# A change to a kernel

A Trainium2 kernel in raw Bass. Each change is traced through the code before it is run; then its result is given, and at the end why.

## The reference

~~~python
import numpy as np
import jax
import jax.numpy as jnp
def _softmax(x, axis=-1):
    return jax.nn.softmax(x, axis=axis)
def _gelu(x):
    return jax.nn.gelu(x, approximate=True)
def _silu(x):
    return jax.nn.silu(x)
def _sigmoid(x):
    return jax.nn.sigmoid(x)
def _layernorm(x, axis=-1, eps=1e-05):
    m = jnp.mean(x, axis=axis, keepdims=True)
    v = jnp.var(x, axis=axis, keepdims=True)
    return (x - m) / jnp.sqrt(v + eps)
def _scatter_add(tgt, idx, src, axis=0):
    return tgt.at[idx].add(src)
def _segment_sum(src, seg, n):
    return jax.ops.segment_sum(src, seg, n)
kernel_name = 'mk_cond_resid_d2_seqx_r4_64bf8c'
def setup_inputs(seed: int=0):
    np.random.seed(seed)
    _w = jnp.asarray
    def _rec_inputs():
        import jax
        import jax.numpy as jnp
        _rk = jax.random.key(seed)
        x = -0.0003929 + 0.9999 * jax.random.normal(jax.random.fold_in(_rk, 1), (16, 256, 512), jnp.float32)
        _lenS = 256 - jax.random.randint(jax.random.fold_in(_rk, 7), (16,), 0, max(1, 256 // 4) + 1, jnp.int32)
        _lenS2 = 256 - jax.random.randint(jax.random.fold_in(_rk, 8), (16,), 0, max(1, 256 // 4) + 1, jnp.int32)
        cond_2048 = 0.00782532 + 1.00527 * jax.random.normal(jax.random.fold_in(_rk, 11), (16, 512), jnp.float32)
        return (x, cond_2048)
    x, cond_2048 = _rec_inputs()
    def _L0_cond_setup():
        import jax, jax.numpy as jnp
        import numpy as np
        HEADS = 16
        EPS = 1e-06
        def _rms_norm(x, g):
            xf = x.astype(jnp.float32)
            y = xf * jax.lax.rsqrt(jnp.mean(xf * xf, axis=-1, keepdims=True) + EPS)
            return y.astype(x.dtype) * g
        key = jax.random.key(seed)
        ks = jax.random.split(key, 6)
        b, n, dim, emb_dim = (4, 512, 512, 512)
        d_head = dim // HEADS
        return {'x': jax.random.normal(ks[0], (b, n, dim), jnp.float32), 'emb': jax.random.normal(ks[1], (b, 1, emb_dim), jnp.float32), 'W_emb': jax.random.normal(ks[2], (emb_dim, 2 * dim), jnp.float32) * emb_dim ** (-0.5), 'b_emb': jnp.zeros((2 * dim,), jnp.float32), 'g_norm': jnp.ones((dim,), jnp.float32), 'W_qkv': jax.random.normal(ks[3], (dim, 3 * dim), jnp.float32) * dim ** (-0.5), 'g_q': jnp.ones((d_head,), jnp.float32), 'g_k': jnp.ones((d_head,), jnp.float32), 'W_out': jax.random.normal(ks[4], (dim, dim), jnp.float32) * dim ** (-0.5)}
    _L0_cond_all = _L0_cond_setup()
    _L0_cond_in = {k: v for k, v in _L0_cond_all.items() if k in ('W_emb', 'b_emb', 'g_norm', 'W_qkv', 'g_q', 'g_k', 'W_out')}
    del _L0_cond_all
    def _L1_cond_setup():
        import jax, jax.numpy as jnp
        import numpy as np
        B, T, D = (16, 128, 512)
        key = jax.random.key(seed)
        k0, k1, k2, k3 = jax.random.split(key, 4)
        scale = 1.0 / np.sqrt(D)
        return {'initial_state': jax.random.normal(k0, (B, D), jnp.float32), 'inputs': jax.random.normal(k1, (B, T, D), jnp.float32), 'W_ih': jax.random.normal(k2, (D, 3 * D), jnp.float32) * scale, 'W_hh': jax.random.normal(k3, (D, 3 * D), jnp.float32) * scale, 'b_ih': jnp.zeros((3 * D,), jnp.float32), 'b_hh': jnp.zeros((3 * D,), jnp.float32)}
    _L1_cond_all = _L1_cond_setup()
    _L1_cond_in = {k: v for k, v in _L1_cond_all.items() if k in ('W_ih', 'W_hh', 'b_ih', 'b_hh')}
    del _L1_cond_all
    return {'x': x, 'cond_2048': cond_2048, 'L0_cond_W_emb': _L0_cond_in['W_emb'], 'L0_cond_b_emb': _L0_cond_in['b_emb'], 'L0_cond_g_norm': _L0_cond_in['g_norm'], 'L0_cond_W_qkv': _L0_cond_in['W_qkv'], 'L0_cond_g_q': _L0_cond_in['g_q'], 'L0_cond_g_k': _L0_cond_in['g_k'], 'L0_cond_W_out': _L0_cond_in['W_out'], 'L1_cond_W_ih': _L1_cond_in['W_ih'], 'L1_cond_W_hh': _L1_cond_in['W_hh'], 'L1_cond_b_ih': _L1_cond_in['b_ih'], 'L1_cond_b_hh': _L1_cond_in['b_hh']}
def reference(x, cond_2048, L0_cond_W_emb, L0_cond_b_emb, L0_cond_g_norm, L0_cond_W_qkv, L0_cond_g_q, L0_cond_g_k, L0_cond_W_out, L1_cond_W_ih, L1_cond_W_hh, L1_cond_b_ih, L1_cond_b_hh):
    import jax
    import jax.numpy as jnp
    def _L0_cond_ref(x, emb, W_emb, b_emb, g_norm, W_qkv, g_q, g_k, W_out):
        import jax, jax.numpy as jnp
        import numpy as np
        HEADS = 16
        EPS = 1e-06
        def _rms_norm(x, g):
            xf = x.astype(jnp.float32)
            y = xf * jax.lax.rsqrt(jnp.mean(xf * xf, axis=-1, keepdims=True) + EPS)
            return y.astype(x.dtype) * g
        b, n, dim = x.shape
        h = HEADS
        d = dim // h
        scale_shift = emb @ W_emb + b_emb
        scale, shift = jnp.split(scale_shift, 2, axis=-1)
        xn = _rms_norm(x, g_norm) * (1.0 + scale) + shift
        qkv = xn @ W_qkv
        qkv = qkv.reshape(b, n, 3, h, d)
        q, k, v = jnp.moveaxis(qkv, 2, 0)
        q = jnp.swapaxes(q, 1, 2)
        k = jnp.swapaxes(k, 1, 2)
        v = jnp.swapaxes(v, 1, 2)
        q = _rms_norm(q, g_q)
        k = _rms_norm(k, g_k)
        logits = jnp.einsum('bhqd,bhkd->bhqk', q, k) * d ** (-0.5)
        attn = jax.nn.softmax(logits, axis=-1)
        o = jnp.einsum('bhqk,bhkd->bhqd', attn, v)
        o = jnp.swapaxes(o, 1, 2).reshape(b, n, dim)
        return o + o @ W_out
    def _L1_cond_ref(initial_state, inputs, W_ih, W_hh, b_ih, b_hh):
        import jax, jax.numpy as jnp
        import numpy as np
        B, T, D = (16, 128, 512)
        def cell(h, x):
            gi = x @ W_ih + b_ih
            gh = h @ W_hh + b_hh
            i_r, i_z, i_n = jnp.split(gi, 3, axis=-1)
            h_r, h_z, h_n = jnp.split(gh, 3, axis=-1)
            r = jax.nn.sigmoid(i_r + h_r)
            z = jax.nn.sigmoid(i_z + h_z)
            n = jnp.tanh(i_n + r * h_n)
            h_new = (1.0 - z) * n + z * h
            return (h_new, h_new)
        xs = jnp.swapaxes(inputs, 0, 1)
        _, hs = jax.lax.scan(cell, initial_state, xs)
        return jnp.swapaxes(hs, 0, 1)
    x = x + _L0_cond_ref(x, cond_2048[:, None, :], L0_cond_W_emb, L0_cond_b_emb, L0_cond_g_norm, L0_cond_W_qkv, L0_cond_g_q, L0_cond_g_k, L0_cond_W_out)
    x = x + _L1_cond_ref(cond_2048, x, L1_cond_W_ih, L1_cond_W_hh, L1_cond_b_ih, L1_cond_b_hh)
    return x
_drawn_inputs = setup_inputs
def setup_inputs(seed=0):
    import zlib
    import numpy as np
    out = dict(_drawn_inputs(seed))
    spreads = {'L0_cond_b_emb': (0.0, 0.1),
     'L0_cond_g_norm': (1.0, 0.2),
     'L0_cond_g_q': (1.0, 0.6),
     'L0_cond_g_k': (1.0, 0.6),
     'L1_cond_b_ih': (0.0, 0.311),
     'L1_cond_b_hh': (0.0, 0.499)}
    factors = {}
    for name, (base, spread) in spreads.items():
        noise = np.random.default_rng([zlib.crc32(name.encode()), seed]).standard_normal(out[name].shape)
        drawn = base * np.exp(spread * noise) if base else spread * noise
        out[name] = jnp.asarray(drawn.astype(out[name].dtype))
    for name, factor in factors.items():
        out[name] = (out[name] * factor).astype(out[name].dtype)
    return out
~~~

## The kernel

This version passes the check below. Parts that the changes do not touch are left out, as marked.

~~~python
from contextlib import ExitStack
import concourse.bass as bass
from concourse import mybir
F32 = mybir.dt.float32
F32R = mybir.dt.float32r
BF16 = mybir.dt.bfloat16
ALU = mybir.AluOpType
ACT = mybir.ActivationFunctionType
AXX = mybir.AxisListType.X
NB = 16
T = 256
D = 512
NH = 16
DH = 32
KC = 4
ST = 8
NT = T // ST
EPS = 1e-6
ADDR = 16512
class Sem:
    def __init__(self, handle):
        self.h = handle
        self.n = 0
    def up(self, k):
        self.n += k
        return (self, self.n)
class Queues:
    def __init__(self):
        self.q = {}
    def put(self, engine, fn, waits, sem, k):
        tok = sem.up(k) if sem is not None else None
        self.q.setdefault(engine, []).append((list(waits), fn, sem, k))
        return tok
    def emit(self, engine, eng):
        reached = {}
        for waits, fn, sem, k in self.q.get(engine, []):
            for tok in waits:
                if tok is None:
                    continue
                s, v = tok
                if reached.get(id(s), 0) < v:
                    eng.wait_ge(s.h, v)
                    reached[id(s)] = v
            ins = fn(eng)
            if sem is not None:
                ins.then_inc(sem.h, k)
def cond_resid_kernel(nc, x, cond, W_emb, b_emb, g_norm, W_qkv, g_q, g_k, W_out, W_ih, W_hh, b_ih, b_hh, out):
    gscr = nc.dram_tensor("gscr", [NT, 128, 3 * D], F32, kind="Internal").ap()
    xscr = nc.dram_tensor("xscr", [NB, T, D], F32, kind="Internal").ap()
    with ExitStack() as ctx:
        def sem(name):
            return Sem(ctx.enter_context(nc.semaphore(name)))
        Q = Queues()
        def pe(fn, *waits, inc=None):
            return Q.put("pe", fn, waits, inc, 1)
        def dve(fn, *waits, inc=None):
            return Q.put("dve", fn, waits, inc, 1)
        def act(fn, *waits, inc=None):
            return Q.put("act", fn, waits, inc, 1)
        before = [None]
        def pool(fn, *waits, inc):
            before[0] = Q.put("pool", fn, [before[0], *waits], inc, 1)
            return before[0]
        def dma(dst, src, *waits, inc):
            return Q.put("sp", lambda e: e.dma_start(dst, src), waits, inc, 16)
        arena = ctx.enter_context(nc.sbuf_tensor("arena", [128, 207 * 1024 // 4], F32))
        base = [ADDR]
        def sb(name, shape, dt=F32):
            n = 2 if dt == BF16 else 4
            for k in shape[1:]:
                n *= k
            h = nc.alloc_sbuf_tensor_at(name, shape, dt, offset=base[0])
            base[0] += (n + 31) // 32 * 32
            assert base[0] <= ADDR + 207 * 1024, name
            return h[:]
        ident = sb("ident", [128, 128])
# ... lines 77 to 95 left out
        bias = sb("bias", [128, 3 * D])
# ... lines 97 to 100 left out
        st = [(sb(f"kst{e}", [128, 4, 2, KC, 128], F32R), sb(f"qst{e}", [128, 4, 2, KC, 128], F32R)) for e in range(2)]
# ... lines 102 to 107 left out
        xl = sb("xl", [128, KC, T], F32R)
# ... lines 109 to 114 left out
        x1s = sb("x1s", [128, 2, D])
        V = sb("V", [128, 2, 2, D])
        sq = sb("sq", [128, 2, D])
        P = sb("P", [128, 2, 4, T])
        PT = sb("PT", [128, 4, 2, 128])
        base[0] = a_st
        wemb = sb("wemb", [128, KC, 2 * D])
        wstage = sb("wstage", [128, KC, 3 * D])
        cnat = sb("cnat", [NB, D])
        vnat = sb("vnat", [14, 128])
        assert base[0] <= a_kh
        base[0] = a_w
        whh = sb("whh", [128, KC, 3 * D])
        wih = sb("wih", [128, KC, 3 * D])
        assert base[0] <= a_st
        GI = sb("GI", [128, 2, ST, 4, 128])
        assert base[0] <= a_st + 2 * 16384
        base[0] = a_kh
        nat = sb("nat", [128, 2, 3 * D])
        x1T = sb("x1T", [128, 2, KC, 128])
        assert base[0] <= a_xf
        x1n = sb("x1n", [128, 2, D])
        assert base[0] <= a_xh
        outG = sb("outG", [128, 2, ST, 128])
        assert base[0] <= a_xb
        hG = sb("hG", [128, 2, 128])
        hT = sb("hT", [128, 128])
        bhn = sb("bhn", [128, 128])
        v_r, v_u, v_v, v_w, v_n, v_az, v_z, v_d = (sb(f"v{k}", [128, 128]) for k in range(8))
        assert base[0] <= a_xb + 8192
        bhh = outG.rearrange("p e s f -> p (e s f)")[:, 0:3 * D]
        ps = ctx.enter_context(nc.psum_tensor("ps", [128, 8, 512], F32))
        pS = [ps[:, 2 * e:2 * e + 2, :].rearrange("p a (j t) -> p (a j) t", t=T) for e in range(2)]
        pP = ps[:, 4:6, :].rearrange("p a (j k t) -> p (a j) k t", j=2, k=2)
        pO = [ps[:, 6, 128 * e:128 * e + 128] for e in range(2)]
        pR = [ps[:, 6, 256 + 128 * e:384 + 128 * e] for e in range(2)]
        pM = ps[:, 7, :]
        (s_lc, s_lwe, s_lw, s_lwo, s_x, s_xr, s_id, s_cT, s_cTs, s_ss, s_aff, s_ws, s_wi, s_ssx, s_rx, s_xs, s_xT, s_xn,
         s_xh, s_xlo, s_qkv, s_raw, s_sq, s_red, s_rq, s_nrm, s_qT, s_qTs, s_kTs, s_kst, s_qst, s_v, s_S, s_mx, s_ex, s_ri,
         s_rb, s_P, s_pa, s_pd, s_rT, s_pv, s_o, s_op, s_x1) = (
            sem(n) for n in ("s_lc s_lwe s_lw s_lwo s_x s_xr s_id s_cT s_cTs s_ss s_aff s_ws s_wi s_ssx s_rx s_xs s_xT s_xn "
                             "s_xh s_xlo s_qkv s_raw s_sq s_red s_rq s_nrm s_qT s_qTs s_kTs s_kst s_qst s_v s_S s_mx s_ex s_ri "
                             "s_rb s_P s_pa s_pd s_rT s_pv s_o s_op s_x1").split())
        s_xo = [sem("s_xo0"), sem("s_xo1")]
        xtok = {}
        def x_load(b):
            xtok["x"] = dma(xb, x[b].rearrange("(i p) d -> p i d", p=128), xtok.get("xT"), inc=s_x)
        x_load(0)
        dma(cnat, cond, inc=s_lc)
        dma(vnat[0:8, :], b_emb.rearrange("(c p) -> c p", p=128), inc=s_lc)
        dma(vnat[8:12, :], g_norm.rearrange("(c p) -> c p", p=128), inc=s_lc)
        for j in range(4):
            dma(vnat[12:13, 32 * j:32 * j + 32], g_q.rearrange("(o p) -> o p", o=1), inc=s_lc)
            t_cs = dma(vnat[13:14, 32 * j:32 * j + 32], g_k.rearrange("(o p) -> o p", o=1), inc=s_lc)
        t_we = dma(wemb, W_emb.rearrange("(c p) n -> p c n", p=128), inc=s_lwe)
# ... lines 170 to 176 left out
        def x_square(b):
            for i in range(2):
                r = sqn[0] % 2
                sqn[0] += 1
                xtok["ssx"] = act(lambda e, i=i, r=r: e.activation(sq[:, r, :], xb[:, i, :], ACT.Square,
                                                                   accum_out=ssx[:, i:i + 1]),
                                  xtok["x"], sqfree.get(r), xtok.get("rx"), inc=s_ssx)
                sqfree[r] = xtok["ssx"]
            t = pool(lambda e: e.tensor_scalar(msx, ssx, 1.0 / D, EPS, ALU.mult, ALU.add),
                     xtok["ssx"], xtok.get("rx"), inc=s_rx)
            xtok["rx"] = pool(lambda e: e.tensor_tensor(rx, msx, mh[:, 0:2], ALU.pow),
                              t, t_mh, xtok.get("xs"), inc=s_rx)
        def x_scale(b):
            for i in range(2):
                xtok["xs"] = dve(lambda e, i=i: e.tensor_scalar(xb[:, i, :], xb[:, i, :], rx[:, i:i + 1], None, ALU.mult),
                                 xtok["rx"], inc=s_xs)
        misc = {"free": []}
        def x_transpose(b, half):
            v = pM.rearrange("p (c t) -> p c t", c=2)
            waits = [xtok["xs"], t_id, *misc["free"]]
            for k in range(2):
                for i in range(2):
                    c = 2 * half + k
                    last = k == 1 and i == 1
                    tok = pe(lambda e, k=k, i=i, c=c: e.transpose(v[:, k, 128 * i:128 * i + 128],
                                                                  xb[:, i, 128 * c:128 * c + 128], ident),
                             *waits, inc=s_xT if last else None)
            if half:
                xtok["xT"] = tok
# ... lines 206 to 223 left out
        stok = {}
        used = {}
        def project(b, i, g):
            waits = [xtok["xn"], t_ws[g], *misc["free"]]
            m = slice(128 * i, 128 * i + 128)
            n = slice(g * D, (g + 1) * D)
            for c in range(KC):
                for k, (xp, wp) in enumerate(((xh, wqh), (xl, wqh), (xh, wql))):
                    tok = pe(lambda e, c=c, k=k, xp=xp, wp=wp: e.matmul(pM, xp[:, c, m], wp[:, c, n],
                                                                        start=(c == 0 and k == 0),
                                                                        stop=(c == KC - 1 and k == 2)),
                             *waits, inc=s_qkv if (c, k) == (KC - 1, 2) else None)
            xtok["qkv"] = tok
            if g == 2:
# ... lines 238 to 257 left out
        def normalize(b, i, g):
            r, t1, t5 = gtok[(b, i, g)]
            rv = raw[:, r, :].rearrange("p (h d) -> p h d", d=DH)
            t6 = dve(lambda e: e.tensor_tensor(rv, rv, rq[:, r, :].unsqueeze(2).to_broadcast([128, NH, DH]), ALU.mult),
                     t1, t5, inc=s_nrm)
            redfree[("n", r)] = t6
            gtok[(b, i, g)] = (r, t6)
        def turn(b, i, g):
            r, t6 = gtok.pop((b, i, g))
            v = pM.rearrange("p (c t) -> p c t", c=KC)
            waits = [t6, t_id, *misc["free"]]
            for c in range(KC):
                tok = pe(lambda e, c=c: e.transpose(v[:, c, :], raw[:, r, 128 * c:128 * c + 128], ident),
                         *waits, inc=s_qT if c == KC - 1 else None)
            rawfree[r] = tok
            if g == 0:
# ... lines 274 to 282 left out
        def stack(b, g):
            for r in range(4):
                src = ((qh, ql)[r // 2], (kh, kl)[r % 2])[g]
                for j in range(4):
                    t = dma(st[b % 2][1 - g][32 * r:32 * r + 32, j].bitcast(F32), src[32 * j:32 * j + 32].bitcast(F32), gtok[("t", g)],
                            used.get(("S", b - 2)), *t_pre, inc=(s_qst, s_kst)[g])
            stok["qk"[g]] = t
            ready.setdefault(b, []).append(t)
        NU = NB * 8
        at = {}
        def unit(U):
            return U // 8, U % 4, (U % 8) // 4
# ... lines 295 to 307 left out
        def a_exp(U):
            e2 = U % 2
            for j in range(4):
                tok = act(lambda e, j=j: e.activation(P[:, e2, j, :], pS[e2][:, j, :], ACT.Exp, bias=nmx[:, e2, j:j + 1],
                                                      accum_out=rsum[:, e2, j:j + 1]),
                          at[("mx", U)], at.get(("T", U - 2)), at.get(("ri", U - 2)), inc=s_ex if j == 3 else None)
            at[("ex", U)] = tok
            at[("ri", U)] = dve(lambda e: e.reciprocal(rinv[:, e2, :], rsum[:, e2, :]), tok, at.get(("rb", U - 2)), inc=s_ri)
            at[("rb", U)] = dve(lambda e: e.tensor_copy(rB[:, e2, :].rearrange("p (j d) -> p j d", j=4),
                                                        rinv[:, e2, :].unsqueeze(2).to_broadcast([128, 4, DH])),
                                at[("ri", U)], at.get(("rT", U - 2)), inc=s_rb)
# ... lines 319 to 330 left out
            at[("pd", U)] = dve(lambda e: e.tensor_copy(PT[:, 2:4, :, :], pP[:, 2:4, :, :]), at[("T", U)],
                                at.get(("pv", U - 1)), inc=s_pd)
            at[("rc", U)] = act(lambda e: e.copy(rTs[:, e2, :], pR[e2]), at[("rT", U)], at.get(("o", U - 2)), inc=s_pa)
        def a_out(U):
            b, c, i = unit(U)
            e2 = U % 2
            for k in range(2):
                for j in range(4):
                    h = 4 * c + j
                    tok = pe(lambda e, j=j, k=k, h=h: e.matmul(pO[e2][32 * j:32 * j + 32, :],
                                                               V[:, b % 2, k, 32 * h:32 * h + 32], PT[:, j, k, :],
                                                               start=(k == 0), stop=(k == 1)),
                             at[("rc", U)], at[("pd", U)], at.get(("o", U - 1)),
                             inc=s_pv if (j, k) == (3, 1) else None)
            at[("pv", U)] = tok
            if U % 8 == 7:
                used[("pv", b)] = tok
            at[("o", U)] = dve(lambda e: e.tensor_tensor(oT[:, b % 2, c, 128 * i:128 * i + 128], pO[e2], rTs[:, e2, :],
                                                         ALU.mult),
                               tok, at[("rc", U)], used.get(("op", b - 2, i)), inc=s_o)
        def r_load(b):
            xtok["r"] = dma(xres, x[b].rearrange("(i p) d -> p i d", p=128), used.get(("x1", b - 1)), inc=s_xr)
        def out_proj(b, i):
            waits = [at[("o", 8 * b + 4 * i + 3)], t_wi, *misc["free"]]
            for c in range(KC):
                tok = pe(lambda e, c=c: e.matmul(pM, oT[:, b % 2, c, 128 * i:128 * i + 128], wout[:, c, :],
                                                 start=(c == 0), stop=(c == KC - 1)),
                         *waits, inc=s_op if c == KC - 1 else None)
            used[("op", b, i)] = tok
            t = dve(lambda e: e.tensor_tensor(x1s[:, i, :], pM, xres[:, i, :], ALU.add), tok, xtok["r"],
                    used.get(("xo", i)), inc=s_x1)
            misc["free"] = [t]
            if i:
                used[("x1", b)] = t
            used[("xo", i)] = dma(xscr[b, 128 * i:128 * i + 128, :], x1s[:, i, :], t, inc=s_xo[i])
        x_square(0)
        x_scale(0)
        for c in range(KC):
            t_cT = pe(lambda e, c=c: e.transpose(pM[:, NB * c:NB * c + NB], cnat[:, 128 * c:128 * c + 128],
                                                 ident[0:NB, 0:NB]), t_cs, t_id)
        t_vT = pe(lambda e: e.transpose(pM[:, 128:142], vnat, ident[0:14, 0:14]), t_cs, inc=s_cT)
        t_vTs = dve(lambda e: e.tensor_copy(vT, pM[:, 128:142]), t_vT, inc=s_cTs)
        t_cTs = dve(lambda e: e.tensor_copy(condT, pM[:, 0:KC * NB].rearrange("p (c b) -> p c b", c=KC)),
                    t_vT, inc=s_cTs)
        pss = ps[:, 6, 0:2 * KC * NB].rearrange("p (m b) -> p m b", b=NB)
        for m in range(2 * KC):
            for c in range(KC):
                t_ss = pe(lambda e, m=m, c=c: e.matmul(pss[:, m, :], wemb[:, c, 128 * m:128 * m + 128], condT[:, c, :],
                                                       start=(c == 0), stop=(c == KC - 1)),
                          t_cTs, t_we, inc=s_ss if (m, c) == (2 * KC - 1, KC - 1) else None)
        t_a = dve(lambda e: e.tensor_tensor(Aff, pss[:, 0:KC, :], vT[:, 0:KC].unsqueeze(2).to_broadcast([128, KC, NB]),
                                            ALU.add), t_ss, t_vTs, inc=s_aff)
        dve(lambda e: e.tensor_tensor(Shf, pss[:, KC:2 * KC, :], vT[:, KC:2 * KC].unsqueeze(2).to_broadcast([128, KC, NB]),
                                      ALU.add), inc=s_aff)
        t_gq0 = dve(lambda e: e.tensor_scalar(gqs, vT[:, 12:13], float(DH) ** -0.5, None, ALU.mult), inc=s_aff)
        t_gq = dve(lambda e: e.tensor_tensor(gqs, gqs, vT[:, 13:14], ALU.mult), t_gq0, inc=s_aff)
        t_aff = dve(lambda e: e.scalar_tensor_tensor(out=Aff, in0=Aff, scalar=1.0,
                                                     in1=vT[:, 8:12].unsqueeze(2).to_broadcast([128, KC, NB]),
                                                     op0=ALU.add, op1=ALU.mult), t_a, inc=s_aff)
        misc["free"] = [t_cTs]
        t_ws = {}
# ... lines 392 to 424 left out
        def slots(b):
            n, m = b + 1, b + 2
            s = {k: [] for k in range(16)}
            def place(k, f, *a):
                s[k].append(lambda: f(*a))
            if m < NB:
                place(0, x_load, m)
            if n < NB:
                order = [(0, 1), (1, 1), (0, 0), (1, 0)]
                for k, (i, g) in enumerate(order):
                    place(2 * k + 2, normalize, n, i, g)
                    place(2 * k + 3, turn, n, i, g)
                    place(2 * k, project, n, i, g)
                place(5, stack, n, 1)
                place(9, stack, n, 0)
                place(8, project, n, 0, 2)
                place(10, project, n, 1, 2)
            if b:
                place(1, out_proj, b - 1, 1)
            place(3, r_load, b)
            place(11, out_proj, b, 0)
            if m < NB:
                place(6, x_square, m)
                place(10, x_scale, m)
                place(12, x_transpose, m, 0)
                place(14, x_transpose, m, 1)
            return s
        (s_bl, s_bb, s_bz, s_b0, s_bn, s_bias, s_lwh, s_lwi, s_1T, s_1c, s_g, s_gb, s_rn, s_z, s_tr, s_u, s_w, s_n, s_d,
         s_az, s_tz, s_h, s_hc, s_og) = (
            sem(n) for n in ("s_bl s_bb s_bz s_b0 s_bn s_bias s_lwh s_lwi s_1T s_1c s_g s_gb s_rn s_z s_tr s_u s_w s_n s_d "
                             "s_az s_tz s_h s_hc s_og").split())
        s_xl, s_st, s_gl, s_out = ([sem(f"{n}{e}") for e in range(2)] for n in ("s_xl", "s_st", "s_gl", "s_out"))
        bt = {}
        def b_init():
            t_E = [used[("S", NB - 2)], stok["k"], stok["q"], xtok["qkv"]]
            bt["wi"] = dma(wih, W_ih.rearrange("(c p) n -> p c n", p=128), *t_E, inc=s_lwi)
            for j in range(4):
                bt["wh"] = dma(whh[32 * j:32 * j + 32, :, :],
                               W_hh[128 * j:128 * j + 128, :].rearrange("(c f) n -> f c n", c=KC), *t_E, inc=s_lwh)
            dma(bias, b_ih.rearrange("(o n) -> o n", o=1).to_broadcast([128, 3 * D]), inc=s_bl)
            t_bl = dma(bhh, b_hh.rearrange("(o n) -> o n", o=1).to_broadcast([128, 3 * D]), *t_E, inc=s_bl)
            bt["bias"] = dve(lambda e: e.tensor_tensor(bias[:, 0:2 * D], bias[:, 0:2 * D], bhh[:, 0:2 * D], ALU.add),
                             t_bl, inc=s_bias)
            t_bz = pool(lambda e: e.memset(bhn, 0.0), *t_E, inc=s_bz)
            t_hz = pool(lambda e: e.memset(hG, 0.0), inc=s_bz)
            bt["gz"] = pool(lambda e: e.memset(GI, 0.0), inc=s_bz)
            for k in range(3):
                t_bb = dma(bhn[32 * k:32 * k + 4, :], b_hh[2 * D:3 * D].rearrange("(j f) -> j f", j=4), t_bz, inc=s_bb)
            for j in range(4):
                t_h0 = dma(hG[32 * j:32 * j + 16, 1, :], cond[:, 128 * j:128 * j + 128], t_hz, inc=s_b0)
            parts = [v_r, v_u, v_v]
            rest = [bhn, v_w, v_n]
            t = t_bb
            for k in range(3):
                pk = parts[k].bitcast(BF16)[:, 0:128]
                t = dve(lambda e, k=k, pk=pk: e.tensor_copy(pk, rest[k]), t, inc=s_bn)
                if k < 2:
                    t = dve(lambda e, k=k, pk=pk: e.tensor_tensor(rest[k + 1], rest[k], pk, ALU.subtract), t, inc=s_bn)
            t = dve(lambda e: e.memset(bsum, 0.0), t, inc=s_bn)
            t2 = dve(lambda e: e.memset(selb, 0.0), t, inc=s_bn)
            for k in range(3):
                pk = parts[k].bitcast(BF16)[:, 0:128]
                q = slice(32 * k, 32 * k + 32)
                dve(lambda e, q=q, pk=pk: e.tensor_copy(bsum[q, :], pk[q, :]), t2, inc=s_bn)
                bt["bn"] = dve(lambda e, q=q, k=k: e.tensor_copy(selb[q, :].rearrange("p (j m) -> p j m", j=4),
                                                                 ident[q, 32 * k:32 * k + 4].unsqueeze(2)
                                                                 .to_broadcast([32, 4, 32])), t2, inc=s_bn)
            bt[("hc", -1)] = dve(lambda e: e.transpose(hT, hG[:, 1, :]), t_h0, inc=s_hc)
            bt[("h", -1)] = t_h0
        a_scores(0)
        a_exp(0)
        for U in range(NU):
            b = U // 8
            s = slots(b)
            u = U % 8
            if U + 1 < NU:
                a_scores(U + 1)
            if U:
                a_out(U - 1)
            for f in s[2 * u]:
                f()
            a_turn(U)
            if U + 1 < NU:
                a_exp(U + 1)
            for f in s[2 * u + 1]:
                f()
            if U == 8 * (NB - 1) + 1:
                b_init()
        a_out(NU - 1)
        out_proj(NB - 1, 1)
        t_P = [at[("ex", NU - 1)], at[("pa", NU - 1)], at[("pd", NU - 1)], at[("o", NU - 1)]]
        F = [ps[:, 3, :], ps[:, 4, :], ps[:, 5, :]]
        ffree = {}
        gn = [0]
        x_v = xscr.rearrange("b (t s) d -> t s b d", s=ST)
        t_xo = [(s_xo[i], s_xo[i].n) for i in range(2)]
        def load_x1(tt):
            for s in range(ST):
                bt[("xl", tt)] = dma(x1n[16 * s:16 * s + 16, tt % 2, :], x_v[tt, s], t_xo[tt // (NT // 2)],
                                     bt.get(("1T", tt - 2)), inc=s_xl[tt % 2])
        def f_turn(tt):
            v = F[2].rearrange("p (c t) -> p c t", c=KC)
            for c in range(KC):
                tok = pe(lambda e, c=c: e.transpose(v[:, c, :], x1n[:, tt % 2, 128 * c:128 * c + 128], ident),
                         bt[("xl", tt)], bt.get(("1c", tt - 1)), *t_P, inc=s_1T if c == KC - 1 else None)
            bt[("1T", tt)] = tok
            bt[("1c", tt)] = act(lambda e: e.copy(x1T[:, tt % 2, :, :], v), tok, bt.get(("gi", tt - 2)), inc=s_1c)
            if tt + 2 < NT:
                load_x1(tt + 2)
        def f_gate(tt, g, h, c):
            if (h, c) == (0, 0):
                bt["gb"] = gn[0] % 2
                gn[0] += 1
            k = bt["gb"]
            last = (h, c) == (1, KC - 1)
            n = slice(256 * h, 256 * h + 256)
            tok = pe(lambda e: e.matmul(F[k][:, n], x1T[:, tt % 2, c, :], wih[:, c, g * D + 256 * h:g * D + 256 * h + 256],
                                        start=(c == 0), stop=(c == KC - 1)),
                     bt[("1c", tt)], bt["wi"], ffree.get(k), *t_P, inc=s_g if last else None)
            if last:
                t = dve(lambda e: e.tensor_tensor(nat[:, tt % 2, g * D:(g + 1) * D], F[k], bias[:, g * D:(g + 1) * D], ALU.add),
                        tok, bt["bias"], bt.get(("st", tt - 2)), inc=s_gb)
                ffree[k] = t
                if g == 2:
                    bt[("gi", tt)] = tok
                    bt[("st", tt)] = dma(gscr[tt], nat[:, tt % 2, :], t, inc=s_st[tt % 2])
                    if ("used", tt - 2) in bt or tt < 2:
                        load_g(tt)
        def load_g(tt):
            v = gscr[tt].rearrange("(s b) (g j f) -> j s b g f", s=ST, g=3, j=4)
            w = xscr.rearrange("b (t s) (j f) -> t j b s f", s=ST, j=4)
            waits = [bt["gz"], *bt.get(("used", tt - 2), [])]
            for j in range(4):
                dma(GI[32 * j:32 * j + 16, tt % 2, :, 3, :], w[tt, j], t_xo[tt // (NT // 2)], *waits, inc=s_gl[tt % 2])
            for j in range(4):
                for s in range(ST):
                    bt[("gl", tt)] = dma(GI[32 * j:32 * j + 16, tt % 2, s, 0:3, :], v[j, s], bt[("st", tt)], *waits,
                                         inc=s_gl[tt % 2])
        def inject(t):
            pe(lambda e: e.matmul(ps[:, 0, 0:128], ident, GI[:, (t // ST) % 2, t % ST, 0, :], start=True, stop=False,
                                  skip_group_check=True),
               bt[("gl", t // ST)], bt.get(("v", t - 1)), *(t_P if t == 0 else []))
            pe(lambda e: e.matmul(ps[:, 0, 128:256], selb, bsum, start=False, stop=False, skip_group_check=True), bt["bn"])
        whg = whh.rearrange("p c (g n) -> p c g n", g=3)
        def step(t, fill):
            tt, s = t // ST, t % ST
            e2 = tt % 2
            gi = GI[:, e2, s, :, :]
            hp, hn = hG[:, (t + 1) % 2, :], hG[:, t % 2, :]
            for c in range(KC):
                for j in range(4):
                    t_rn = pe(lambda e, c=c, j=j: e.matmul(ps[32 * j:32 * j + 32, 0, 0:256], hT[:, 32 * c:32 * c + 32],
                                                           whg[:, c, 0:3:2, 128 * j:128 * j + 128],
                                                           start=False, stop=(c == KC - 1), skip_group_check=True),
                              bt[("hc", t - 1)], bt["wh"], inc=s_rn if (c, j) == (KC - 1, 3) else None)
            for c in range(KC):
                for j in range(4):
                    t_zz = pe(lambda e, c=c, j=j: e.matmul(ps[32 * j:32 * j + 32, 1, 0:128], hT[:, 32 * c:32 * c + 32],
                                                           whg[:, c, 1, 128 * j:128 * j + 128],
                                                           start=(c == 0), stop=(c == KC - 1)),
                              bt.get(("az", t - 1)), inc=s_z if (c, j) == (KC - 1, 3) else None)
            bt[("tr", t)] = act(lambda e: e.activation(v_r, ps[:, 0, 0:128], ACT.Tanh, scale=0.5), t_rn, bt.get(("v", t - 1)),
                                inc=s_tr)
            bt[("v", t)] = dve(lambda e: e.scalar_tensor_tensor(out=v_v, in0=v_r, scalar=1.0, in1=ps[:, 0, 128:256],
                                                                op0=ALU.add, op1=ALU.mult), bt[("tr", t)], inc=s_u)
            t_w1 = dve(lambda e: e.scalar_tensor_tensor(out=v_w, in0=v_v, scalar=0.5, in1=gi[:, 2, :], op0=ALU.mult,
                                                        op1=ALU.add), bt[("v", t)], bt.get(("n", t - 1)), inc=s_w)
            bt[("n", t)] = act(lambda e: e.activation(v_n, v_w, ACT.Tanh), t_w1, bt.get(("h", t - 1)), inc=s_n)
            bt[("az", t)] = dve(lambda e: e.tensor_tensor(v_az, ps[:, 1, 0:128], gi[:, 1, :], ALU.add), t_zz,
                                bt.get(("tz", t - 1)), inc=s_az)
            bt[("tz", t)] = act(lambda e: e.activation(v_z, v_az, ACT.Tanh, scale=0.5), bt[("az", t)], inc=s_tz)
            t_d1 = dve(lambda e: e.tensor_tensor(v_d, hp, v_n, ALU.subtract), bt[("n", t)], bt[("h", t - 1)], inc=s_d)
            t_d2 = dve(lambda e: e.scalar_tensor_tensor(out=v_d, in0=v_z, scalar=1.0, in1=v_d, op0=ALU.add, op1=ALU.mult),
                       t_d1, bt[("tz", t)], inc=s_d)
            bt[("h", t)] = dve(lambda e: e.scalar_tensor_tensor(out=hn, in0=v_d, scalar=0.5, in1=v_n, op0=ALU.mult,
                                                                op1=ALU.add), t_d2, bt.get(("og", t - 2)), inc=s_h)
            if t < T - 1:
                bt[("hc", t)] = dve(lambda e: e.transpose(hT, hn), bt[("h", t)], t_zz, inc=s_hc)
            for f in fill:
                f()
            bt[("og", t)] = pool(lambda e: e.tensor_tensor(outG[:, e2, s, :], hn, gi[:, 3, :], ALU.add), bt[("h", t)],
                                 bt[("gl", tt)], bt["bias"], bt.get(("out", tt - 2)), inc=s_og)
            if s == ST - 1:
                o_v = out.rearrange("b (t s) (j f) -> t j b s f", s=ST, j=4)
                for j in range(4):
                    bt[("out", tt)] = dma(o_v[tt, j], outG[32 * j:32 * j + 16, e2, :, :], bt[("og", t)], inc=s_out[e2])
                bt[("used", tt)] = [bt[("og", t)], bt[("az", t)], bt[("h", t)]]
                if ("st", tt + 2) in bt:
                    load_g(tt + 2)
            if t < T - 1:
                inject(t + 1)
        def pieces(tt):
            p = [lambda g=g, h=h, c=c: f_gate(tt, g, h, c) for g in range(3) for h in range(2) for c in range(KC)]
            return [lambda: (f_turn(tt), p[0]())] + p[1:]
        load_x1(0)
        load_x1(1)
        for f in pieces(0):
            f()
        todo = [f for tt in range(1, NT) for f in pieces(tt)]
        done = 0
        inject(0)
        for t in range(T):
            n = 5 if done < 24 else 4 if done < 24 + 3 * t else 3
            step(t, todo[done:done + n])
            done = min(done + n, len(todo))
        assert done == len(todo)
        block = ctx.enter_context(nc.Block())
        @block.sync
        def _(eng):
            Q.emit("sp", eng)
            for z in (*s_out, *s_st, *s_xo):
                eng.wait_ge(z.h, z.n)
        @block.tensor
        def _(eng):
            Q.emit("pe", eng)
        @block.vector
        def _(eng):
            Q.emit("dve", eng)
        @block.scalar
        def _(eng):
            Q.emit("act", eng)
        @block.gpsimd
        def _(eng):
            Q.emit("pool", eng)
_INS = ['x', 'cond_2048', 'L0_cond_W_emb', 'L0_cond_b_emb', 'L0_cond_g_norm', 'L0_cond_W_qkv', 'L0_cond_g_q',
        'L0_cond_g_k', 'L0_cond_W_out', 'L1_cond_W_ih', 'L1_cond_W_hh', 'L1_cond_b_ih', 'L1_cond_b_hh']
_OUTS = [((16, 256, 512), 'float32')]
def kernel(**inputs):
# ... lines 653 to 658 left out
    for name in _INS:
        a = _np.ascontiguousarray(inputs[name])
        arrays[f"in_{name}_dram"] = a
        args.append(nc.dram_tensor(f"in_{name}_dram", a.shape, _mybir.dt.from_np(a.dtype), kind="ExternalInput").ap())
    for i, (shape, dtype) in enumerate(_OUTS):
        dt = _mybir.dt.from_np(_np.dtype(dtype))
        args.append(nc.dram_tensor(f"out_{i}_dram", shape, dt, kind="ExternalOutput").ap())
# ... lines 666 to 670 left out
~~~

## The check

Each version is built for the chip and then run in the instruction-level simulator with its race detector on. The run must end, and the outputs must be finite and agree with the reference within bounds. A version can fail by a data race, a semaphore race, a deadlock, NaN or inf, wrong values, a read of memory that it has not written, or a refusal by the build. The simulator fills memory that was never written with NaN and refuses most reads of bytes that still belong to an earlier tile. The race detector takes semaphore waits and drains, with what follows from them, as order. Queue order serves between TensorE's matmuls and transposes, except in the row-tile case below; on another engine it does not order a compute instruction's write after an earlier compute instruction's read, whatever the distance. It also counts as data races, when nothing orders them, two engines on one PSUM bank and 32-partition quadrant, reads included; two matmuls from different row tiles of one tiling mode into one bank and quadrant; and two Pool instructions in which different Q7 cores both read or both write the same 16 partitions, the cores being counted from each operand's start partition. A wait on an engine's compute instruction covers its earlier compute instructions. Most reads of SBUF or PSUM bytes last written under another tensor's name are refused, padding included.

## Change 1, to the kernel above

~~~diff
--- before.py
+++ after.py
@@ -45,8 +45,8 @@
             if sem is not None:
                 ins.then_inc(sem.h, k)
 def cond_resid_kernel(nc, x, cond, W_emb, b_emb, g_norm, W_qkv, g_q, g_k, W_out, W_ih, W_hh, b_ih, b_hh, out):
-    gscr = nc.dram_tensor("gscr", [NT, 128, 3 * D], F32, kind="Internal").ap()
-    xscr = nc.dram_tensor("xscr", [NB, T, D], F32, kind="Internal").ap()
+    gscr = nc.dram_tensor("gscr", [NT, 128, 4, 3, 128], F32, kind="Internal").ap()
+    xscr = nc.dram_tensor("xscr", [T, NB, D], F32, kind="Internal").ap()
     with ExitStack() as ctx:
         def sem(name):
             return Sem(ctx.enter_context(nc.semaphore(name)))
@@ -140,7 +140,7 @@
         hG = sb("hG", [128, 2, 128])
         hT = sb("hT", [128, 128])
         bhn = sb("bhn", [128, 128])
-        v_r, v_u, v_v, v_w, v_n, v_az, v_z, v_d = (sb(f"v{k}", [128, 128]) for k in range(8))
+        v_r, v_u, v_v, v_w, v_n, v_z, v_d = (sb(f"v{k}", [128, 128]) for k in range(7))
         assert base[0] <= a_xb + 8192
         bhh = outG.rearrange("p e s f -> p (e s f)")[:, 0:3 * D]
         ps = ctx.enter_context(nc.psum_tensor("ps", [128, 8, 512], F32))
@@ -362,7 +362,7 @@
             misc["free"] = [t]
             if i:
                 used[("x1", b)] = t
-            used[("xo", i)] = dma(xscr[b, 128 * i:128 * i + 128, :], x1s[:, i, :], t, inc=s_xo[i])
+            used[("xo", i)] = dma(xscr[128 * i:128 * i + 128, b, :], x1s[:, i, :], t, inc=s_xo[i])
         x_square(0)
         x_scale(0)
         for c in range(KC):
@@ -448,15 +448,82 @@
                 place(10, x_scale, m)
                 place(12, x_transpose, m, 0)
                 place(14, x_transpose, m, 1)
+            if n == NB:
+                place(2, b_init)
+                place(12, first_turn)
+                for g in range(3):
+                    place(13 + g, first_gate, g)
             return s
         (s_bl, s_bb, s_bz, s_b0, s_bn, s_bias, s_lwh, s_lwi, s_1T, s_1c, s_g, s_gb, s_rn, s_z, s_tr, s_u, s_w, s_n, s_d,
-         s_az, s_tz, s_h, s_hc, s_og) = (
+         s_tz, s_h, s_hc, s_og) = (
             sem(n) for n in ("s_bl s_bb s_bz s_b0 s_bn s_bias s_lwh s_lwi s_1T s_1c s_g s_gb s_rn s_z s_tr s_u s_w s_n s_d "
-                             "s_az s_tz s_h s_hc s_og").split())
+                             "s_tz s_h s_hc s_og").split())
         s_xl, s_st, s_gl, s_out = ([sem(f"{n}{e}") for e in range(2)] for n in ("s_xl", "s_st", "s_gl", "s_out"))
         bt = {}
+        t_P = []
+        F = [ps[:, 3, :], ps[:, 4, :], ps[:, 5, :]]
+        ffree = {}
+        gn = [0]
+        x_v = xscr.rearrange("(t s) b d -> t (s b) d", s=ST)
+        def t_xo(tt):
+            i = tt // (NT // 2)
+            return (s_xo[i], s_xo[i].n)
+        def load_x1(tt):
+            bt[("xl", tt)] = dma(x1n[:, tt % 2, :], x_v[tt], t_xo(tt), *bt["E"], bt.get(("1T", tt - 2)), inc=s_xl[tt % 2])
+        def f_turn(tt, bank=F[2], free=()):
+            v = bank.rearrange("p (c t) -> p c t", c=KC)
+            for c in range(KC):
+                tok = pe(lambda e, c=c: e.transpose(v[:, c, :], x1n[:, tt % 2, 128 * c:128 * c + 128], ident),
+                         bt[("xl", tt)], bt.get(("1c", tt - 1)), *(free or t_P), inc=s_1T if c == KC - 1 else None)
+            bt[("1T", tt)] = tok
+            bt[("1c", tt)] = act(lambda e: e.copy(x1T[:, tt % 2, :, :], v), tok, bt.get(("gi", tt - 2)), inc=s_1c)
+            if 2 <= tt + 2 < NT:
+                load_x1(tt + 2)
+        def f_gate(tt, g, h, c):
+            if (h, c) == (0, 0):
+                bt["gb"] = gn[0] % 2
+                gn[0] += 1
+            k = bt["gb"]
+            last = (h, c) == (1, KC - 1)
+            n = slice(256 * h, 256 * h + 256)
+            tok = pe(lambda e: e.matmul(F[k][:, n], x1T[:, tt % 2, c, :], wih[:, c, g * D + 256 * h:g * D + 256 * h + 256],
+                                        start=(c == 0), stop=(c == KC - 1)),
+                     bt[("1c", tt)], bt["wi"], *ffree.get(k, t_P), inc=s_g if last else None)
+            if last:
+                ffree[k] = [store_gate(tt, g, F[k], tok)]
+        def store_gate(tt, g, bank, tok):
+            t = dve(lambda e: e.tensor_tensor(nat[:, tt % 2, g * D:(g + 1) * D], bank, bias[:, g * D:(g + 1) * D], ALU.add),
+                    tok, bt["bias"], bt.get(("st", tt - 2)), inc=s_gb)
+            bt[("st", tt)] = dma(gscr[tt, :, :, g, :], nat[:, tt % 2, g * D:(g + 1) * D].rearrange("p (j f) -> p j f", j=4),
+                                 t, inc=s_st[tt % 2])
+            if g == 2:
+                bt[("gi", tt)] = tok
+                if ("used", tt - 2) in bt or tt < 2:
+                    load_g(tt)
+            return t
+        def first_turn():
+            load_x1(0)
+            load_x1(1)
+            f_turn(0, pM, misc["free"])
+            misc["free"] = [bt[("1c", 0)]]
+        def first_gate(g):
+            waits = [bt[("1c", 0)], bt["wi"], *misc["free"]]
+            for c in range(KC):
+                tok = pe(lambda e, c=c: e.matmul(pM, x1T[:, 0, c, :], wih[:, c, g * D:(g + 1) * D],
+                                                 start=(c == 0), stop=(c == KC - 1)),
+                         *waits, inc=s_g if c == KC - 1 else None)
+            misc["free"] = [store_gate(0, g, pM, tok)]
+        def load_g(tt):
+            v = gscr[tt].rearrange("(s b) j g f -> j b s (g f)", s=ST)
+            w = xscr.rearrange("(t s) b (j f) -> t j b s f", s=ST, j=4)
+            waits = [bt["gz"], *bt.get(("used", tt - 2), [])]
+            for j in range(4):
+                dma(GI[32 * j:32 * j + 16, tt % 2, :, 3, :], w[tt, j], t_xo(tt), *waits, inc=s_gl[tt % 2])
+            for j in range(4):
+                bt[("gl", tt)] = dma(GI[32 * j:32 * j + 16, tt % 2, :, 0:3, :].rearrange("p s g f -> p s (g f)"), v[j],
+                                     bt[("st", tt)], *waits, inc=s_gl[tt % 2])
         def b_init():
-            t_E = [used[("S", NB - 2)], stok["k"], stok["q"], xtok["qkv"]]
+            t_E = bt["E"] = [used[("S", NB - 2)], stok["k"], stok["q"], xtok["qkv"]]
             bt["wi"] = dma(wih, W_ih.rearrange("(c p) n -> p c n", p=128), *t_E, inc=s_lwi)
             for j in range(4):
                 bt["wh"] = dma(whh[32 * j:32 * j + 32, :, :],
@@ -508,62 +575,15 @@
                 a_exp(U + 1)
             for f in s[2 * u + 1]:
                 f()
-            if U == 8 * (NB - 1) + 1:
-                b_init()
         a_out(NU - 1)
         out_proj(NB - 1, 1)
-        t_P = [at[("ex", NU - 1)], at[("pa", NU - 1)], at[("pd", NU - 1)], at[("o", NU - 1)]]
-        F = [ps[:, 3, :], ps[:, 4, :], ps[:, 5, :]]
-        ffree = {}
-        gn = [0]
-        x_v = xscr.rearrange("b (t s) d -> t s b d", s=ST)
-        t_xo = [(s_xo[i], s_xo[i].n) for i in range(2)]
-        def load_x1(tt):
-            for s in range(ST):
-                bt[("xl", tt)] = dma(x1n[16 * s:16 * s + 16, tt % 2, :], x_v[tt, s], t_xo[tt // (NT // 2)],
-                                     bt.get(("1T", tt - 2)), inc=s_xl[tt % 2])
-        def f_turn(tt):
-            v = F[2].rearrange("p (c t) -> p c t", c=KC)
-            for c in range(KC):
-                tok = pe(lambda e, c=c: e.transpose(v[:, c, :], x1n[:, tt % 2, 128 * c:128 * c + 128], ident),
-                         bt[("xl", tt)], bt.get(("1c", tt - 1)), *t_P, inc=s_1T if c == KC - 1 else None)
-            bt[("1T", tt)] = tok
-            bt[("1c", tt)] = act(lambda e: e.copy(x1T[:, tt % 2, :, :], v), tok, bt.get(("gi", tt - 2)), inc=s_1c)
-            if tt + 2 < NT:
-                load_x1(tt + 2)
-        def f_gate(tt, g, h, c):
-            if (h, c) == (0, 0):
-                bt["gb"] = gn[0] % 2
-                gn[0] += 1
-            k = bt["gb"]
-            last = (h, c) == (1, KC - 1)
-            n = slice(256 * h, 256 * h + 256)
-            tok = pe(lambda e: e.matmul(F[k][:, n], x1T[:, tt % 2, c, :], wih[:, c, g * D + 256 * h:g * D + 256 * h + 256],
-                                        start=(c == 0), stop=(c == KC - 1)),
-                     bt[("1c", tt)], bt["wi"], ffree.get(k), *t_P, inc=s_g if last else None)
-            if last:
-                t = dve(lambda e: e.tensor_tensor(nat[:, tt % 2, g * D:(g + 1) * D], F[k], bias[:, g * D:(g + 1) * D], ALU.add),
-                        tok, bt["bias"], bt.get(("st", tt - 2)), inc=s_gb)
-                ffree[k] = t
-                if g == 2:
-                    bt[("gi", tt)] = tok
-                    bt[("st", tt)] = dma(gscr[tt], nat[:, tt % 2, :], t, inc=s_st[tt % 2])
-                    if ("used", tt - 2) in bt or tt < 2:
-                        load_g(tt)
-        def load_g(tt):
-            v = gscr[tt].rearrange("(s b) (g j f) -> j s b g f", s=ST, g=3, j=4)
-            w = xscr.rearrange("b (t s) (j f) -> t j b s f", s=ST, j=4)
-            waits = [bt["gz"], *bt.get(("used", tt - 2), [])]
-            for j in range(4):
-                dma(GI[32 * j:32 * j + 16, tt % 2, :, 3, :], w[tt, j], t_xo[tt // (NT // 2)], *waits, inc=s_gl[tt % 2])
-            for j in range(4):
-                for s in range(ST):
-                    bt[("gl", tt)] = dma(GI[32 * j:32 * j + 16, tt % 2, s, 0:3, :], v[j, s], bt[("st", tt)], *waits,
-                                         inc=s_gl[tt % 2])
+        t_P[:] = [at[("ex", NU - 1)], at[("pa", NU - 1)], at[("pd", NU - 1)], at[("o", NU - 1)]]
         def inject(t):
             pe(lambda e: e.matmul(ps[:, 0, 0:128], ident, GI[:, (t // ST) % 2, t % ST, 0, :], start=True, stop=False,
                                   skip_group_check=True),
                bt[("gl", t // ST)], bt.get(("v", t - 1)), *(t_P if t == 0 else []))
+            pe(lambda e: e.matmul(ps[:, 1, 0:128], ident, GI[:, (t // ST) % 2, t % ST, 1, :], start=True, stop=False,
+                                  skip_group_check=True), bt.get(("tz", t - 1)))
             pe(lambda e: e.matmul(ps[:, 0, 128:256], selb, bsum, start=False, stop=False, skip_group_check=True), bt["bn"])
         whg = whh.rearrange("p c (g n) -> p c g n", g=3)
         def step(t, fill):
@@ -581,8 +601,8 @@
                 for j in range(4):
                     t_zz = pe(lambda e, c=c, j=j: e.matmul(ps[32 * j:32 * j + 32, 1, 0:128], hT[:, 32 * c:32 * c + 32],
                                                            whg[:, c, 1, 128 * j:128 * j + 128],
-                                                           start=(c == 0), stop=(c == KC - 1)),
-                              bt.get(("az", t - 1)), inc=s_z if (c, j) == (KC - 1, 3) else None)
+                                                           start=False, stop=(c == KC - 1), skip_group_check=True),
+                              inc=s_z if (c, j) == (KC - 1, 3) else None)
             bt[("tr", t)] = act(lambda e: e.activation(v_r, ps[:, 0, 0:128], ACT.Tanh, scale=0.5), t_rn, bt.get(("v", t - 1)),
                                 inc=s_tr)
             bt[("v", t)] = dve(lambda e: e.scalar_tensor_tensor(out=v_v, in0=v_r, scalar=1.0, in1=ps[:, 0, 128:256],
@@ -590,9 +610,8 @@
             t_w1 = dve(lambda e: e.scalar_tensor_tensor(out=v_w, in0=v_v, scalar=0.5, in1=gi[:, 2, :], op0=ALU.mult,
                                                         op1=ALU.add), bt[("v", t)], bt.get(("n", t - 1)), inc=s_w)
             bt[("n", t)] = act(lambda e: e.activation(v_n, v_w, ACT.Tanh), t_w1, bt.get(("h", t - 1)), inc=s_n)
-            bt[("az", t)] = dve(lambda e: e.tensor_tensor(v_az, ps[:, 1, 0:128], gi[:, 1, :], ALU.add), t_zz,
-                                bt.get(("tz", t - 1)), inc=s_az)
-            bt[("tz", t)] = act(lambda e: e.activation(v_z, v_az, ACT.Tanh, scale=0.5), bt[("az", t)], inc=s_tz)
+            bt[("tz", t)] = act(lambda e: e.activation(v_z, ps[:, 1, 0:128], ACT.Tanh, scale=0.5), t_zz, bt.get(("h", t - 1)),
+                                inc=s_tz)
             t_d1 = dve(lambda e: e.tensor_tensor(v_d, hp, v_n, ALU.subtract), bt[("n", t)], bt[("h", t - 1)], inc=s_d)
             t_d2 = dve(lambda e: e.scalar_tensor_tensor(out=v_d, in0=v_z, scalar=1.0, in1=v_d, op0=ALU.add, op1=ALU.mult),
                        t_d1, bt[("tz", t)], inc=s_d)
@@ -608,7 +627,7 @@
                 o_v = out.rearrange("b (t s) (j f) -> t j b s f", s=ST, j=4)
                 for j in range(4):
                     bt[("out", tt)] = dma(o_v[tt, j], outG[32 * j:32 * j + 16, e2, :, :], bt[("og", t)], inc=s_out[e2])
-                bt[("used", tt)] = [bt[("og", t)], bt[("az", t)], bt[("h", t)]]
+                bt[("used", tt)] = [bt[("og", t)], bt[("h", t)]]
                 if ("st", tt + 2) in bt:
                     load_g(tt + 2)
             if t < T - 1:
@@ -616,15 +635,11 @@
         def pieces(tt):
             p = [lambda g=g, h=h, c=c: f_gate(tt, g, h, c) for g in range(3) for h in range(2) for c in range(KC)]
             return [lambda: (f_turn(tt), p[0]())] + p[1:]
-        load_x1(0)
-        load_x1(1)
-        for f in pieces(0):
-            f()
         todo = [f for tt in range(1, NT) for f in pieces(tt)]
         done = 0
         inject(0)
         for t in range(T):
-            n = 5 if done < 24 else 4 if done < 24 + 3 * t else 3
+            n = 5 if done < 24 else 4 if done < 3 * t + 12 else 3
             step(t, todo[done:done + n])
             done = min(done + n, len(todo))
         assert done == len(todo)
~~~

### Trace

1. The hunks in order.
 - `gscr` becomes `[NT, 128, 4, 3, 128]` and `xscr` becomes `[T, NB, D]`.
 - `v_az` goes, so `v_z` and `v_d` move down 512 bytes.
 - `out_proj` writes `xscr[128*i:..., b, :]`.
 - `slots(15)` gains `b_init` (2), `first_turn` (12) and `first_gate` (13 to 15).
 - `s_az` goes.
 - The phase-B helpers move up. `load_x1` is one DMA, `store_gate` stores each gate separately, and `load_g` uses 8 DMAs instead of 36.
 - `t_P` becomes a list filled later.
 - `inject` adds gate 1 into bank 1, and the z matmuls use `start=False`.
 - `tz` reads PSUM directly.
 - `used` loses `az`.
 - The initial `pieces(0)` calls go.
 - Pacing changes from `24 + 3 * t` to `3 * t + 12`.

2. Layouts. `xscr[128i:128i+128, b, :]` takes 128 rows t from `x1s[:, i, :]`. `x_v` groups `(s b)`, so partition 16s+b holds row 8tt+s of batch b, as the eight former DMAs gave. `gscr[tt, :, :, g, :]` is [128,4,128], which matches `nat` viewed as `p (j f)`. The load view `j b s (g f)` gives [16,8,384] for each j. The destination `0:3` of four 128-blocks merges to 384 contiguous elements. Shapes and meanings agree.

3. Does the earlier `b_init` overwrite live bytes? It runs at U=121, slot 2, before `a_turn(121)`. `t_E` holds `used[("S", 14)]`, both `stack(15)` tokens and `xtok["qkv"]`, all issued during batch 14. GI takes 2*8*4*128*4 = 32768 bytes, which is `st[0]`. Batch 15 uses `st[1]`. The memsets follow `t_bz`, which waits on `*t_E`, through the pool chain. `r_load(15)` now sits behind these DMAs on the sync queue, but none of them waits for anything later, so this place closes without a cycle. The address lines for `xb` and `xres` are left out; only the removal of `v_az` alters that tail, and it shrinks it.

4. Is the first tile loaded before its rows exist? `first_turn` runs at U=126, after `out_proj(15, 0)` at slot 11. `t_xo(0)` then reads `s_xo[0].n` = 16*16 = 256, which needs all sixteen half-0 stores. Tiles 0, 1 and 2 need rows 0 to 23, all in half 0. `load_x1(16)` comes from `f_turn(14)`, long after `out_proj(15, 1)`, so `s_xo[1].n` is 256 there. `load_x1(2)` waits for `("1T", 0)`, which waited for the first load, so `s_xl[0]` is never ambiguous.

5. Bank 7 hand-over. `first_turn` waits for `misc["free"]`, the add of `out_proj(15, 0)`, then sets it to the ACT copy `("1c", 0)`. `first_gate(0)` waits for that copy, and each gate leaves its DVE add as the next `misc["free"]`. `out_proj(15, 1)` picks up gate 2's add. Each gate's first matmul has `start=True` over 512 fp32 columns, one bank. `nat` and `x1T` overlay the kh region; their writers follow matmuls that wait for `bt["wi"]` or transposes that wait for the load, and both of those carry `bt["E"]`.

6. Gate z in bank 1. `inject` writes `ps[:, 1, 0:128]` with `start=True`, after `tz` of step t-1. The z matmuls then accumulate. The Trainium skill's PSUM page says that a first matmul clears the written-bits of its bank and quadrants and later ones add where the bit is set. All four quadrants and 128 columns are set, so the sum is GI gate 1 plus the z product. Bank 0's group is untouched. For t=0 the first injected matmul carries `t_P`, and the queue's earlier wait serves the second one. `v_z` is reused only after `("h", t - 1)`.

7. Is `used` still enough without `az`? The reads of GI gates 0 and 1 are now TensorE reads in `inject`. They lead to `t_rn` and `t_zz`, then `tr` and `tz`, then `h`. `og` covers gate 3, and gate 2 is read by DVE before `h`. `[og, h]` covers all four.

8. What does the key `("st", tt)` now mean? Formerly it was set only under `if g == 2`. Now `bt[("st", tt)] = dma(gscr[tt, :, :, g, :], ...)` runs for every g, so the key exists after gate 0. `step` still tests `if ("st", tt + 2) in bt: load_g(tt + 2)`. Can that test fall between gates? The pacing decides.

9. Pacing by hand, `done` after each step:
 - t=0 to 4: 5, 10, 15, 20, 25.
 - t=5: 25 < 27, so 29.
 - t=6: 29 < 30, so 33.
 - t=7: 33 < 33 fails, so 36.
 - t=8: 36 < 36 fails, so 39.
 
 From there `done` is 3t+15. Tile 2 owns pieces 24 to 47: gate 0 ends at 32 done, gate 1 at 40, gate 2 at 48. At t=7, `done` is 36: gate 0 of tile 2 is stored, gate 1 is half issued, and gate 2 has not begun. The fill loop precedes the test in `step`. A middle check at t=8tt+7 gives 24(tt+1)+12, so the same holds for every tile while work remains. Under the old rule, t=7 gave 37 pieces and the key was absent; once the old rule settled at 3t+27, the test met exactly 24(tt+2), a complete tile. `todo` has 31*24 = 744 pieces and is exhausted before t=255, so the assert holds.

10. Following t=7. `bt[("used", 0)]` is set, then `load_g(2)` is queued on sync. Its wait on `bt[("st", 2)]` is gate 0's store only. Its j DMAs read `gscr[2]` for all three gates, 384 elements per row. The stores of gates 1 and 2 are queued later and wait only for their own DVE add `t`. Nothing makes them wait for the `s_gl[0]` increments of that load. The Trainium skill's DMA page states that DMAs on one queue are not ordered with each other; only a completion semaphore orders them. The read of `gscr[2]` gate 1 and its write are therefore unordered.

11. A second consequence. When gate 2 of tile 2 is stored at t=11, `("used", 0) in bt` holds and `load_g(2)` runs again. It writes the same GI bytes as the first load, with waits on `gz`, `used` and `st`, none of them on `s_gl`. That is an unordered write after write in SBUF. The first load also copies gate 1 and 2 bytes of `gscr[2]` that nobody has written. The second load replaces them and `bt[("gl", 2)]` is renewed before `inject(16)`, so a settled run might still give right numbers.

12. Weighing. Layout, bank 7, bank 1 accumulation and `t_E` all closed. The fault is the `("st", ...)` key set at gate 0 together with the slower pacing: `load_g(2)` is issued too early, then repeated. The unordered DRAM read and write, and the doubled GI write, follow on every schedule. The copy of unwritten DRAM bytes is the rival symptom, though it passes only through DMAs and is overwritten before an engine uses it. The forecast is a data race on `gscr` or GI at tile 2.

Verdict before the run: it fails with a data race (chance of passing: 5 in 100).

### Result

The version produced NaN or inf.

~~~text
NonfiniteError: gscr has 32768 nan elements, 66.66666666666666%
~~~

## Trying a fix

Step 8 names the fault, steps 9 and 10 its order: `load_g(2)` follows gate 0's store alone. One j DMA reads 16*8*384 = 49152 elements of `gscr`; unwritten gates 1 and 2 are 32768, the message's two thirds. The test needs `("gi", tt + 2)`, set only at gate 2.

~~~diff
--- before.py
+++ after.py
@@ -629,5 +629,5 @@
                     bt[("out", tt)] = dma(o_v[tt, j], outG[32 * j:32 * j + 16, e2, :, :], bt[("og", t)], inc=s_out[e2])
                 bt[("used", tt)] = [bt[("og", t)], bt[("h", t)]]
-                if ("st", tt + 2) in bt:
+                if ("gi", tt + 2) in bt:
                     load_g(tt + 2)
             if t < T - 1:
~~~

At t=7 the test now finds no key, so tile 2 is loaded once, at t=11, after `used` of tile 0 exists and all three stores have tokens. Its wait counts all three, and `inject(16)` is issued later, at t=15. Had gate 2 come first, `step` would issue the only load. No space or semaphore is added. What remains is a second fault in the moved phase-B start, where some address lines are left out. Chance of passing: 88 in 100.

The patched version passed the check.

The run confirms that testing `("gi", tt + 2)` in `step` is enough for the check; the patched version was not run on a chip. The patch cures the fault: `load_g` is queued once per tile, after all three stores. It gives up only an early load that could not be right, and keeps the per-gate stores. Setting the `st` key only at gate 2 would also serve. "What remains is a second fault" was a guess at left-out address lines; the run showed none.

## Why change 1 failed

The check decides this case: never-written memory holds NaN, and a version fails by NaN, here in `gscr`, which is not an output. Before the change, `st` was set only under `g == 2`, so its presence meant a complete tile.

On a chip (not run) the early load copies stale bytes and the repeat rewrites the same GI bytes, those of block 3 unordered. The Trainium skill's DMA page says that only a completion semaphore orders two DMAs.

The trace in hindsight. Steps 8 to 11 reached the cause and the arithmetic of the pacing stands. Step 12 went wrong in ranking: it set aside the unwritten copy because it "passes only through DMAs and is overwritten before an engine uses it". That assumed that NaN in a DMA's source cannot fail a version. The message shows that it can, in an internal DRAM tensor, and step 10 already had the load queued when gates 1 and 2 had no data.

Step 11 found the two GI loads unordered, which holds for their block-3 DMAs. Step 12 also made "the slower pacing" part of the fault, which is false: the old rule gives 37 pieces at t=7, past the 32 that end gate 0 of tile 2 and short of the 48 that end gate 2, so with the new key the test would have queued the same early load.

The races named in steps 10 and 11 follow from the code, but no run shows them, since the failing run stopped at the NaN. The patched version has neither.

To carry over. When one store is split into several under a dictionary key, find every test of that key as well as every wait on it, and run the pacing to see whether a test falls between the parts. If an early load then covers bytes with no store yet, the NaN in its source can fail the check, as the message here shows, even if no engine ever uses those bytes.
